# A change to a kernel

A Trainium2 kernel in Tile for eight cores. Each change is traced through the code before it is run; then its result is given, and at the end why.

## The inputs

From the reference program:

~~~python
kernel_name = 'mk_decoder_preln_d1_seqx_r8_1c11e7'
~~~

The reference program's inputs, by name, type and shape, before any split over the cores:

~~~text
x: bfloat16 [16, 256, 128]
ctx_1024: bfloat16 [16, 1601, 128]
L0_attn_Wqkv: bfloat16 [8, 24]
L0_attn_bqkv: bfloat16 [24]
L0_attn_Wr: bfloat16 [128, 128]
L0_attn_br: bfloat16 [128]
L0_xattn_W: bfloat16 [128, 128]
L0_xattn_b: bfloat16 [128]
L0_ffn_gate_w: bfloat16 [8, 128]
L0_ffn_gate_bias: bfloat16 [8]
L0_ffn_w1: bfloat16 [8, 256, 128]
L0_ffn_w2: bfloat16 [8, 128, 256]
L0_ffn_w3: bfloat16 [8, 256, 128]
L0_ffn_sw1: bfloat16 [256, 128]
L0_ffn_sw2: bfloat16 [128, 256]
L0_ffn_sw3: bfloat16 [256, 128]
~~~

## The kernel

This version passes the check below.

~~~python
import concourse.bass as bass
import concourse.tile as tile
from concourse import mybir
F32 = mybir.dt.float32
BF16 = mybir.dt.bfloat16
ALU = mybir.AluOpType
ACTF = mybir.ActivationFunctionType
AX = mybir.AxisListType
NB = 2
T = 512
M = 1601
NC_ = 13
LAST = 65
E = 8
EPS = 1e-5
def input_shard_spec():
    sh = (("core_a", "core_b", "hbm"), None, None)
    return {"x": sh, "ctx_1024": sh}
def dram(ap, offset, dims):
    return bass.AP(ap, offset, dims)
def kernel(tc, ins, outs):
    nc = tc.nc
    x, ctx = ins["x"], ins["ctx_1024"]
    Wqkv, bqkv, Wr, br = (ins["L0_attn_" + k] for k in ("Wqkv", "bqkv", "Wr", "br"))
    Wx, bx = ins["L0_xattn_W"], ins["L0_xattn_b"]
    gw, gb, w1, w2, w3, sw1, sw2, sw3 = (
        ins["L0_ffn_" + k] for k in ("gate_w", "gate_bias", "w1", "w2", "w3", "sw1", "sw2", "sw3"))
    out = outs[0]
    import contextlib
    with contextlib.ExitStack() as es:
        es.enter_context(tc.block(name="main", schedule_with_timeline_sim=True))
        cp = es.enter_context(tc.tile_pool(name="const", bufs=1))
        wk = es.enter_context(tc.tile_pool(name="work", bufs=2))
        p1 = es.enter_context(contextlib.ExitStack())
        ps_sc = p1.enter_context(tc.tile_pool(name="ps_sc", bufs=2, space=bass.MemoryType.PSUM))
        ps_t = p1.enter_context(tc.tile_pool(name="ps_t", bufs=2, space=bass.MemoryType.PSUM))
        ps_a = p1.enter_context(tc.tile_pool(name="ps_a", bufs=2, space=bass.MemoryType.PSUM))
        pools = {"sc": ps_sc, "t": ps_t, "a": ps_a}
        def sb(shape, dt, name):
            return cp.tile(shape, dt, name=name, tag=name)
        x_sb = sb([128, 4, 128], BF16, "x_sb")
        xv = x.rearrange("b (q p) d -> p (b q) d", p=128)
        nc.sync.dma_start(out=x_sb[:, 0:2, :], in_=xv[:, 0:2, :])
        wrep = sb([128, 24], BF16, "wrep")
        nc.scalar.dma_start(out=wrep[:], in_=dram(Wqkv, 0, [[0, 16], [24, 8], [1, 24]]))
        bq = sb([128, 2], BF16, "bq")
        nc.sync.dma_start(out=bq[:, 1:2], in_=dram(bqkv, 8, [[0, 16], [1, 8], [1, 1]]))
        nc.scalar.dma_start(out=bq[:, 0:1], in_=dram(bqkv, 0, [[0, 16], [1, 8], [1, 1]]))
        bv = sb([128, 8], BF16, "bv")
        nc.scalar.dma_start(out=bv[:], in_=dram(bqkv, 16, [[0, 128], [1, 8]]))
        nc.sync.dma_start(out=x_sb[:, 2:4, :], in_=xv[:, 2:4, :])
        wr = sb([128, 128], BF16, "wr")
        nc.sync.dma_start(out=wr[:], in_=Wr[:, :])
        brr = sb([128, 128], BF16, "brr")
        nc.vector.memset(brr[:], 0.0)
        nc.sync.dma_start(out=brr[0:1, :], in_=dram(br, 0, [[128, 1], [1, 128]]))
        bxc = sb([128, 1], BF16, "bxc")
        nc.sync.dma_start(out=bxc[:], in_=dram(bx, 0, [[1, 128], [1, 1]]))
        wxT = sb([128, 128], BF16, "wxT")
        nc.sync.dma_start_transpose(out=wxT[:], in_=Wx[:, :])
        gws = sb([8, 128], BF16, "gws")
        nc.sync.dma_start(out=gws[:], in_=gw[:, :])
        gbb = sb([128, 8], BF16, "gbb")
        nc.sync.dma_start(out=gbb[:], in_=dram(gb, 0, [[0, 128], [1, 8]]))
        ctx1 = [sb([128, NC_, 132], BF16, f"ctx1_{b}") for b in range(NB)]
        ctxT = [sb([128, NC_ * 128], BF16, f"ctxT{b}") for b in range(NB)]
        for b in range(NB):
            c = ctx1[b]
            nc.sync.dma_start_transpose(out=ctxT[b][:, 0:1600], in_=ctx[b, 0:1600, :])
            nc.sync.dma_start(out=ctxT[b][:, 1600:1601], in_=dram(ctx, (b * M + 1600) * 128, [[1, 128], [1, 1]]))
            nc.sync.dma_start(out=c[:, 0:12, 0:128],
                              in_=dram(ctx, b * M * 128, [[128, 128], [128 * 128, 12], [1, 128]]))
            nc.sync.dma_start(out=c[0:LAST, 12, 0:128],
                              in_=dram(ctx, (b * M + 1536) * 128, [[128, LAST], [1, 128]]))
        w1T = sb([128, 9, 256], BF16, "w1T")
        w3T = sb([128, 9, 256], BF16, "w3T")
        w2T = sb([128, 2, 9, 128], BF16, "w2T")
        for (dst, src, ssrc) in ((w1T, w1, sw1), (w3T, w3, sw3)):
            nc.sync.dma_start_transpose(out=dst[:, 0, :], in_=ssrc[:, :])
            nc.sync.dma_start_transpose(out=dst[:, 1:9, :].rearrange("p e i -> p (e i)"),
                                        in_=src.rearrange("e i d -> (e i) d"))
        for h in range(2):
            nc.sync.dma_start_transpose(out=w2T[:, h, 0, :], in_=sw2[:, h * 128:(h + 1) * 128])
            nc.sync.dma_start_transpose(out=w2T[:, h, 1:9, :].rearrange("p e d -> p (e d)"),
                                        in_=w2.rearrange("e d i -> (e d) i")[:, h * 128:(h + 1) * 128])
        wu = sb([128, 512], BF16, "wu")
        mhalf = sb([128, 4], F32, "mhalf")
        ident = sb([128, 128], BF16, "ident")
        hm = sb([128, 16], F32, "hm")
        bd = sb([128, 3, 16, 8], BF16, "bd")
        rm = sb([128, 4], F32, "rm")
        bqf = sb([128, 2], F32, "bqf")
        bxf = sb([128, 1], F32, "bxf")
        triu = sb([128, 128], BF16, "triu")
        tril = sb([128, 128], BF16, "tril")
        ones = sb([128, 128], BF16, "ones")
        v1 = sb([128, 4, 16, 9], BF16, "v1")
        perm = sb([128, 2, 2, 128], BF16, "perm")
        def const_first():
            nc.gpsimd.memset(mhalf[:], -0.5)
            nc.gpsimd.memset(hm[:], 1.0)
            nc.gpsimd.affine_select(out=hm[:], in_=hm[:], pattern=[[-8, 16]], compare_op=ALU.is_ge,
                                    fill=0.0, base=0, channel_multiplier=1)
            nc.gpsimd.affine_select(out=hm[:], in_=hm[:], pattern=[[8, 16]], compare_op=ALU.is_ge,
                                    fill=0.0, base=7, channel_multiplier=-1)
            nc.gpsimd.memset(ident[:], 1.0)
            nc.gpsimd.affine_select(out=ident[:], in_=ident[:], pattern=[[-1, 128]], compare_op=ALU.is_equal,
                                    fill=0.0, base=0, channel_multiplier=1)
            nc.gpsimd.memset(tril[:], 1.0)
            nc.gpsimd.affine_select(out=tril[:], in_=tril[:], pattern=[[1, 128]], compare_op=ALU.is_gt,
                                    fill=0.0, base=0, channel_multiplier=-1)
            nc.gpsimd.memset(v1[:, :, :, 8:9], 1.0)
        def const_more():
            nc.gpsimd.memset(ones[:], 1.0)
            nc.gpsimd.memset(triu[:], 1.0)
            nc.gpsimd.affine_select(out=triu[:], in_=triu[:], pattern=[[-1, 128]], compare_op=ALU.is_ge,
                                    fill=0.0, base=0, channel_multiplier=1)
        def const_last():
            for b in range(NB):
                nc.gpsimd.memset(ctx1[b][:, :, 128:129], 1.0)
                nc.gpsimd.memset(ctxT[b][:, M:], 0.0)
            nc.gpsimd.memset(perm[:], 1.0)
            nc.gpsimd.affine_select(out=perm[:], in_=perm[:], pattern=[[-1, 2], [128, 2], [-2, 128]], compare_op=ALU.is_equal,
                                    fill=0.0, base=0, channel_multiplier=1)
        vcopy = nc.vector.tensor_copy
        scopy = nc.scalar.copy
        def bd_build(q):
            nc.vector.tensor_tensor(out=bd[:, q],
                                    in0=wrep[:, q * 8:(q + 1) * 8].unsqueeze(1).to_broadcast([128, 16, 8]),
                                    in1=hm[:].unsqueeze(2).to_broadcast([128, 16, 8]), op=ALU.mult)
        def pst(shape, dt):
            return pools["t"].tile(shape, dt, name="pst", tag="pst")
        def psc():
            return pools["sc"].tile([128, 1024], F32, name="sc", tag="sc")
        def pacc(shape):
            return pools["a"].tile(shape, F32, name="pacc", tag="pacc")
        def ln_stats(xin, n, nm):
            st = wk.tile([128, n, 6], F32, name="st" + nm)
            mv = wk.tile([128, n, 2], F32, name="mv" + nm)
            rs = wk.tile([128, n, 1], F32, name="rs" + nm)
            for i in range(n):
                nc.vector.bn_stats(out=st[:, i, :], in_=xin[:, i, :])
            for i in range(n):
                nc.vector.bn_aggr(out=mv[:, i, :], in_=st[:, i, :])
            nc.vector.tensor_scalar(out=rs[:], in0=mv[:, :, 1:2], scalar1=EPS, scalar2=None, op0=ALU.add)
            nc.gpsimd.tensor_tensor(out=rs[:, :, 0], in0=rs[:, :, 0], in1=mhalf[:, 0:n], op=ALU.pow)
            return mv, rs
        def ln_apply(xin, xout, n, mv, rs):
            for i in range(n):
                nc.vector.tensor_scalar(out=xout[:, i, :], in0=xin[:, i, :], scalar1=mv[:, i, 0:1], scalar2=rs[:, i, :],
                                        op0=ALU.subtract, op1=ALU.mult)
        def layernorm(xin, xout, n, nm):
            ln_apply(xin, xout, n, *ln_stats(xin, n, nm))
        def transposes(dst, srcs, eng, pool):
            p = pool([128, 1024], BF16)
            w = 0
            for s in srcs:
                k = s.shape[0]
                nc.tensor.transpose(out=p[:, w:w + k], in_=s, identity=ident[0:k, 0:k])
                w += k
            eng(out=dst[:, 0:w], in_=p[:, 0:w])
        xn1 = sb([128, 4, 128], BF16, "xn1")
        xn1T = sb([128, T], BF16, "xn1T")
        qT = sb([128, T], BF16, "qT")
        kT = sb([128, T], BF16, "kT")
        kTm = sb([128, 4, T], BF16, "kTm")
        x1 = sb([128, 4, 128], F32, "x1")
        x2 = sb([128, 4, 128], F32, "x2")
        xn2T = sb([128, T], BF16, "xn2T")
        xn3T = sb([128, T], BF16, "xn3T")
        gwT = sb([128, 8], BF16, "gwT")
        def colsl(b):
            return slice(b * 256, b * 256 + 256)
        def sa_proj(b):
            cols = colsl(b)
            transposes(xn1T[:, cols], [xn1[:, 2 * b + i, :] for i in range(2)], vcopy, pst)
            p = pst([128, 512], F32)
            nc.tensor.matmul(p[:, 256:512], lhsT=bd[:, 1].rearrange("p h e -> p (h e)"), rhs=xn1T[:, cols],
                             start=True, stop=True, skip_group_check=True)
            nc.tensor.matmul(p[:, 0:256], lhsT=bd[:, 0].rearrange("p h e -> p (h e)"), rhs=xn1T[:, cols],
                             start=False, stop=True, skip_group_check=True)
            nc.vector.tensor_scalar(out=kT[:, cols], in0=p[:, 256:512], scalar1=bqf[:, 1:2], scalar2=None, op0=ALU.add)
            nc.scalar.activation(out=qT[:, cols], in_=p[:, 0:256], func=ACTF.Identity, bias=bqf[:, 0:1])
        def sa_mask(b, i):
            cols = colsl(b)
            nc.vector.tensor_scalar(out=kTm[:, i, cols], in0=kT[:, cols], scalar1=rm[:, i:i + 1], scalar2=None, op0=ALU.mult)
        def sa_v(b):
            pv = pst([128, 2, 128], F32)
            for i in range(2):
                t = 2 * b + i
                nc.tensor.matmul(pv[:, i, :], lhsT=xn1T[:, t * 128:(t + 1) * 128], rhs=bd[:, 2].rearrange("p h e -> p (h e)"),
                                 start=(i == 0), stop=True, skip_group_check=True)
            nc.vector.tensor_tensor(out=v1[:, 2 * b:2 * b + 2, :, 0:8], in0=pv[:].rearrange("p t (h e) -> p t h e", e=8),
                                    in1=bv[:].unsqueeze(1).unsqueeze(1).to_broadcast([128, 2, 16, 8]), op=ALU.add)
        po_sa = {}
        po_ca = {}
        def v_of(t):
            return v1[:, t].rearrange("p h e -> p (h e)")
        def sa_units(t):
            if t % 2:
                return [(t, a, c) for c in range(2) for a in range(2)]
            return [(t, a, None) for a in range(2)]
        def sa_heads(unit):
            t, a, c = unit
            b = t // 2
            for m in range(4):
                for n in range(2):
                    if c is None:
                        yield n * 512 + m * 128, m, 2 * a + n, 2 * b
                    else:
                        yield n * 512 + m * 128, 2 * c + m // 2, 2 * a + n, 2 * b + m % 2
        mask_turn = [0]
        def sa_S(unit):
            t, a, c = unit
            s = psc()
            for col, i, j, kb in sa_heads(unit):
                r = slice(32 * j, 32 * j + 32)
                nc.tensor.matmul(s[:, col:col + 128], lhsT=kTm[r, i, kb * 128:(kb + 1) * 128],
                                 rhs=qT[r, t * 128:(t + 1) * 128], start=(col % 512 == 0), stop=True, skip_group_check=True)
            pe = wk.tile([128, 1024], BF16, name="pexp", tag="pexp", bufs=4)
            nc.scalar.activation(out=pe[:], in_=s[:], func=ACTF.Exp, scale=float(8 ** -0.5))
            dg = pe[:].rearrange("p (m q) -> p m q", q=128)
            w = 8
            if c is not None:
                dg = dg[:, 1::2, :]
                w = 4
            if mask_turn[0] % 2 == 0:
                nc.vector.tensor_tensor(out=dg, in0=dg, in1=tril[:].unsqueeze(1).to_broadcast([128, w, 128]), op=ALU.mult)
            else:
                nc.gpsimd.affine_select(out=dg, in_=dg, pattern=[[0, w], [1, 128]],
                                        compare_op=ALU.is_gt, fill=0.0, base=0, channel_multiplier=-1)
            mask_turn[0] += 1
            return pe
        def sa_PV(unit, pe):
            t, a, c = unit
            b = t // 2
            if t not in po_sa:
                po_sa[t] = pacc([128, 512])
                po = po_sa[t]
                nc.tensor.matmul(po[:, 0:144], lhsT=triu[:], rhs=v_of(t), start=True, stop=False, skip_group_check=True)
                if t % 2 == 0:
                    nc.tensor.matmul(po[:, 0:144], lhsT=ones[:], rhs=v_of(t + 1), start=False, stop=False, skip_group_check=True)
            po = po_sa[t]
            for col, i, j, kb in sa_heads(unit):
                h = 4 * j + i
                hs = slice(9 * h, 9 * h + 9)
                nc.tensor.matmul(po[:, hs], lhsT=pe[:, col:col + 128], rhs=v_of(kb)[:, hs], start=False, stop=True,
                                 skip_group_check=True)
            nc.tensor.matmul(po[:, 256:512], lhsT=wu[:, 0:128], rhs=wu[:, 0:256], start=False, stop=True, skip_group_check=True)
        q2 = {}
        def chain_sa(t):
            tc_ = slice(t * 128, (t + 1) * 128)
            po3 = po_sa[t][:, 0:144].rearrange("p (h e) -> p h e", e=9)
            ri = wk.tile([128, 16, 1], F32, name="ri")
            nc.vector.reciprocal(out=ri[:], in_=po3[:, :, 8:9])
            on = wk.tile([128, 16, 8], BF16, name="on")
            nc.vector.tensor_tensor(out=on[:], in0=po3[:, :, 0:8], in1=ri[:].to_broadcast([128, 16, 8]), op=ALU.mult)
            oT = wk.tile([128, 128], BF16, name="oT")
            transposes(oT[:], [on[:].rearrange("p h e -> p (h e)")], vcopy, pst)
            x1p = pst([128, 1, 128], F32)
            nc.tensor.matmul(x1p[:, 0, :], lhsT=ident[:], rhs=x_sb[:, t, :], start=True, stop=False, skip_group_check=True)
            nc.tensor.matmul(x1p[:, 0, :], lhsT=ones[:], rhs=brr[:], start=False, stop=False, skip_group_check=True)
            nc.tensor.matmul(x1p[:, 0, :], lhsT=oT[:], rhs=wr[:], start=False, stop=True, skip_group_check=True)
            st = ln_stats(x1p, 1, "b")
            vcopy(out=x1[:, t, :], in_=x1p[:, 0, :])
            xn = wk.tile([128, 1, 128], BF16, name="xn2")
            ln_apply(x1[:, t:t + 1, :], xn[:], 1, *st)
            transposes(xn2T[:, tc_], [xn[:, 0, :]], vcopy, pst)
            p = pst([128, 128], F32)
            nc.tensor.matmul(p[:], lhsT=wxT[:], rhs=xn2T[:, tc_], start=True, stop=True)
            q2[t] = wk.tile([128, 128], BF16, name="q2", bufs=4)
            nc.vector.tensor_scalar(out=q2[t][:], in0=p[:], scalar1=bxf[:], scalar2=None, op0=ALU.add)
        def ca_units(t):
            return [(t, 0, 8), (t, 8, NC_)]
        def ca_S(unit):
            t, lo, hi = unit
            b = t // 2
            s = psc()
            for n, c in enumerate(range(lo, hi)):
                nc.tensor.matmul(s[:, n * 128:(n + 1) * 128], lhsT=ctxT[b][:, c * 128:(c + 1) * 128], rhs=q2[t][:],
                                 start=(n % 4 == 0), stop=True, skip_group_check=True)
            w = (hi - lo) * 128
            pe = wk.tile([128, 1024], BF16, name="pexp", tag="pexp", bufs=4)
            nc.scalar.activation(out=pe[:, 0:w], in_=s[:, 0:w], func=ACTF.Exp)
            return pe
        def ca_PV(unit, pe):
            t, lo, hi = unit
            b = t // 2
            if t not in po_ca:
                po_ca[t] = pacc([128, 132])
            po = po_ca[t]
            for n, c in enumerate(range(lo, hi)):
                k = 128 if c < 12 else LAST
                nc.tensor.matmul(po[:, 0:129], lhsT=pe[0:k, n * 128:(n + 1) * 128], rhs=ctx1[b][0:k, c, 0:129],
                                 start=(c == 0), stop=(c == NC_ - 1), skip_group_check=True)
        def chain_ca(t):
            po = po_ca[t]
            ri = wk.tile([128, 1], F32, name="ri2")
            nc.vector.reciprocal(out=ri[:], in_=po[:, 128:129])
            nc.vector.scalar_tensor_tensor(out=x2[:, t, :], in0=po[:, 0:128], scalar=ri[:],
                                           in1=x1[:, t, :], op0=ALU.mult, op1=ALU.add)
            xn = wk.tile([128, 1, 128], BF16, name="xn3")
            layernorm(x2[:, t:t + 1, :], xn[:], 1, "c")
            transposes(xn3T[:, t * 128:(t + 1) * 128], [xn[:, 0, :]], vcopy, pst)
        cb = sb([128, 4, 8], BF16, "cb")
        xe_t = [None, None]
        def gate(t, use_exp):
            pl = pst([128, 8], F32)
            nc.tensor.matmul(pl[:], lhsT=xn3T[:, t * 128:(t + 1) * 128], rhs=gwT[:], start=True, stop=True)
            S8 = [128, 8]
            mx = wk.tile([128, 1], F32, name="mx")
            ex = wk.tile(S8, F32, name="ex")
            sm = wk.tile([128, 1], F32, name="sm")
            if use_exp:
                nc.vector.tensor_reduce(out=mx[:], in_=pl[:], axis=AX.X, op=ALU.max, negate=True)
                nc.scalar.activation(out=ex[:], in_=pl[:], func=ACTF.Exp, bias=mx[:], accum_out=sm[:])
            else:
                nc.vector.tensor_reduce(out=mx[:], in_=pl[:], axis=AX.X, op=ALU.max)
                lg = wk.tile(S8, F32, name="lg")
                nc.vector.tensor_scalar(out=lg[:], in0=pl[:], scalar1=mx[:], scalar2=None, op0=ALU.subtract)
                th = wk.tile(S8, F32, name="th")
                nc.scalar.activation(out=th[:], in_=lg[:], func=ACTF.Tanh, scale=0.5)
                dn = wk.tile(S8, F32, name="dn")
                nc.vector.tensor_scalar(out=dn[:], in0=th[:], scalar1=-1.0, scalar2=1.0, op0=ALU.mult, op1=ALU.add)
                nc.vector.reciprocal(out=dn[:], in_=dn[:])
                nc.vector.scalar_tensor_tensor(out=ex[:], in0=th[:], scalar=1.0, in1=dn[:], op0=ALU.add, op1=ALU.mult)
                nc.vector.tensor_reduce(out=sm[:], in_=ex[:], axis=AX.X, op=ALU.add)
            bi = wk.tile(S8, F32, name="bi")
            nc.vector.scalar_tensor_tensor(out=bi[:], in0=gbb[:], scalar=sm[:], in1=ex[:], op0=ALU.mult, op1=ALU.add)
            rsm = wk.tile([128, 1], F32, name="rsm")
            nc.vector.reciprocal(out=rsm[:], in_=sm[:])
            m8 = wk.tile(S8, F32, name="m8")
            nc.vector.max(out=m8[:], in_=bi[:])
            scr = wk.tile(S8, F32, name="scr")
            nc.vector.tensor_scalar(out=scr[:], in0=ex[:], scalar1=rsm[:], scalar2=None, op0=ALU.mult)
            nc.vector.scalar_tensor_tensor(out=cb[:, t, :], in0=bi[:], scalar=m8[:, 1:2], in1=scr[:], op0=ALU.is_ge, op1=ALU.mult)
        def expand(b):
            cols = colsl(b)
            cbs = wk.tile([128, 8, 256], BF16, name="cbs")
            xe_t[b] = wk.tile([128, 8, 256], BF16, name="xe")
            for half in range(2):
                s = psc()
                for n in range(4):
                    e = 4 * half + n
                    for i in range(2):
                        nc.tensor.matmul(s[:, n * 256 + i * 128:n * 256 + (i + 1) * 128],
                                         lhsT=cb[:, 2 * b + i, e:e + 1].to_broadcast([128, 128]), rhs=ident[:],
                                         start=(n % 2 == 0 and i == 0), stop=True, skip_group_check=True)
                dst = cbs[:, 4 * half:4 * half + 4, :].rearrange("p e q -> p (e q)")
                (scopy if half == 0 else vcopy)(out=dst, in_=s[:])
                for n in range(0, 4, 2):
                    e = 4 * half + n
                    (nc.vector if half == 0 else nc.gpsimd).tensor_tensor(
                        out=xe_t[b][:, e:e + 2, :], in0=cbs[:, e:e + 2, :],
                        in1=xn3T[:, cols].unsqueeze(1).to_broadcast([128, 2, 256]), op=ALU.mult)
        yp = [None, None]
        hts = {}
        def ffn_h(b, e):
            cols = colsl(b)
            if (9 * b + e) % 3 == 2:
                g1, g3 = pst([128, 512], F32)[:], pst([128, 512], F32)[:]
            else:
                s = psc()
                g1, g3 = s[:, 0:512], s[:, 512:1024]
            xe = xn3T[:, cols] if e == 0 else xe_t[b][:, e - 1, :]
            for h in range(2):
                nc.tensor.matmul(g1[:, h * 256:(h + 1) * 256], lhsT=w1T[:, e, h * 128:(h + 1) * 128], rhs=xn3T[:, cols],
                                 start=(h == 0), stop=True, skip_group_check=True)
            for h in range(2):
                nc.tensor.matmul(g3[:, h * 256:(h + 1) * 256], lhsT=w3T[:, e, h * 128:(h + 1) * 128], rhs=xe,
                                 start=(h == 0), stop=True, skip_group_check=True)
            si = wk.tile([128, 512], BF16, name="si", bufs=3)
            nc.scalar.activation(out=si[:], in_=g1, func=ACTF.Silu)
            hT = wk.tile([128, 2, 256], BF16, name="hT", bufs=4)
            nc.vector.tensor_tensor(out=hT[:].rearrange("p h q -> p (h q)"), in0=si[:], in1=g3, op=ALU.mult)
            hts[b, e] = hT
        def residual_split(b):
            hl = wk.tile([128, 2, 2, 128], BF16, name="hl")
            xx = x2[:, 2 * b:2 * b + 2, :]
            nc.gpsimd.tensor_copy(out=hl[:, 0], in_=xx)
            nc.gpsimd.tensor_tensor(out=hl[:, 1], in0=xx, in1=hl[:, 0], op=ALU.subtract)
            return hl
        def ffn_y(b, e):
            hT = hts[b, e]
            if e == 0:
                yp[b] = pacc([128, 2, 128])
                hl = residual_split(b)
                for i in range(2):
                    for t in range(2):
                        for z in range(2):
                            nc.tensor.matmul(yp[b][:, i, :], lhsT=perm[:, i, t, :], rhs=hl[:, z, t, :],
                                             start=(i == 0 and t == 0 and z == 0), stop=False, skip_group_check=True)
            for h in range(2):
                for i in range(2):
                    nc.tensor.matmul(yp[b][:, i, :], lhsT=hT[:, h, i::2], rhs=w2T[:, h, e, :],
                                     start=False, stop=(e == 8 and h == 1), skip_group_check=True)
        yo = [sb([128, 2, 128], BF16, f"yo{b}") for b in range(NB)]
        def ffn_post(b):
            vcopy(out=yo[b][:], in_=yp[b][:])
        every = [sb([128, 8, 256], BF16, f"every{b}") for b in range(NB)]
        ov = out.rearrange("(r b) (p q) d -> b p r (q d)", r=8, q=2)
        def send(cc, b):
            cc.remote_dma_broadcast_einops(every[b][:], yo[b][:].rearrange("p a d -> p (a d)"),
                                           remote_sem=cc.sems[b], repeat="R p f -> S p R f")
        def recv(cc, b):
            cc.wait_inc(cc.sems[b], 16, acquire=[every[b][:]])
            nc.sync.dma_start(out=ov[b], in_=every[b][:])
        def small_prep():
            p = pst([128, 8], BF16)
            nc.tensor.transpose(out=p[:], in_=gws[:], identity=ident[0:8, 0:8])
            vcopy(out=gwT[:], in_=p[:])
        EN = mybir.EngineType
        warm = wk.tile([128, 1], F32, name="warm")
        with tc.manual_schedule(engines={EN.DVE, EN.Pool}):
            nc.vector.memset(wu[:], 0.0)
            nc.scalar.activation(out=warm[:], in_=wu[:, 0:1], func=ACTF.Exp)
            for r in range(4):
                p = psc()
                for z in range(2):
                    nc.tensor.matmul(p[:, z * 512:(z + 1) * 512], lhsT=wu[:, 0:128], rhs=wu[:], start=True, stop=True)
            const_first()
            x0, x1b = x_sb[:, 0:2, :], x_sb[:, 2:4, :]
            st0 = ln_stats(x0, 2, "a")
            nc.vector.tensor_reduce(out=rm[:], in_=hm[:].rearrange("p (j i) -> p i j", i=4), axis=AX.X, op=ALU.add)
            bd_build(1)
            bd_build(0)
            ln_apply(x0, xn1[:, 0:2, :], 2, *st0)
            const_more()
            nc.vector.tensor_copy(out=bqf[:], in_=bq[:])
            bd_build(2)
            sa_proj(0)
            sa_mask(0, 0)
            sa_mask(0, 1)
            sa_v(0)
            st1 = ln_stats(x1b, 2, "a")
            sa_mask(0, 2)
            sa_mask(0, 3)
            const_last()
            ln_apply(x1b, xn1[:, 2:4, :], 2, *st1)
            nc.vector.tensor_copy(out=bxf[:], in_=bxc[:])
        units = []
        for t in (1, 0, 3, 2):
            units += [("sa",) + u for u in sa_units(t)]
        for t in (1, 0, 3, 2):
            units += [("ca",) + u for u in ca_units(t)]
        pes = {}
        def front(k):
            st, u = units[k][0], units[k][1:]
            pes[k] = (sa_S if st == "sa" else ca_S)(u)
        def back(k):
            st, u = units[k][0], units[k][1:]
            (sa_PV if st == "sa" else ca_PV)(u, pes.pop(k))
            if k + 1 == len(units) or units[k + 1][:2] != units[k][:2]:
                if st == "sa":
                    chain_sa(u[0])
                else:
                    chain_ca(u[0])
                    if u[0] < 2:
                        gate(u[0], True)
                    if u[0] == 0:
                        expand(0)
        front(0)
        n = len(units)
        for k in range(n):
            if k == 1:
                sa_proj(1)
                for i in range(4):
                    sa_mask(1, i)
                sa_v(1)
            if k == 4:
                small_prep()
            if k >= 1:
                back(k - 1)
            if k + 1 < n:
                front(k + 1)
        back(n - 1)
        seq = [(0, e) for e in range(9)] + [(1, e) for e in range(9)]
        for k, (b, e) in enumerate(seq):
            ffn_h(b, e)
            if k == 6:
                for n, (u, v) in enumerate(((w1T[0:1, 8, 255:256], w3T[0:1, 8, 255:256]),
                                            (w2T[0:1, 0, 8, 127:128], w2T[0:1, 1, 8, 127:128]),
                                            (ctxT[0][0:1, 0:1], ctxT[1][0:1, 0:1]),
                                            (wxT[0:1, 0:1], hts[b, e - 2][0:1, 0, 0:1]))):
                    for z in range(2):
                        nc.gpsimd.tensor_tensor(out=every[z][0:1, 0, n:n + 1], in0=u, in1=v, op=ALU.mult)
                cc = es.enter_context(tc.collective(replica_groups=[list(range(8))], shared_outs=[e[:] for e in every], sems=2))
            if k >= 2:
                ffn_y(*seq[k - 2])
            if k == 2:
                gate(3, False)
                gate(2, False)
            if k == 9:
                expand(1)
            if k == 11:
                ffn_post(0)
                send(cc, 0)
        ffn_y(1, 7)
        ffn_y(1, 8)
        ffn_post(1)
        send(cc, 1)
        recv(cc, 0)
        recv(cc, 1)
~~~

## The check

Each version is built for the chip and then run in the instruction-level simulator with its race detector on. The run must end, and the outputs must be finite and agree with the reference within bounds. A version can fail by a data race, a semaphore race, a deadlock, NaN or inf, wrong values, a read of memory that it has not written, or a refusal by the build. The simulator fills memory that was never written with NaN and refuses most reads of bytes that still belong to an earlier tile. Tile gives a tile its slot at its first write; tiles of one tag take their slots in the order in which the code first writes them, while other ready work may be reordered; a deadlock over slots is found when the kernel is built. The race detector takes semaphore waits and drains, with what follows from them, as order. Queue order serves between TensorE's matmuls and transposes, except in the row-tile case below; on another engine it does not order a compute instruction's write after an earlier compute instruction's read, whatever the distance. It also counts as data races, when nothing orders them, two engines on one PSUM bank and 32-partition quadrant, reads included; two matmuls from different row tiles of one tiling mode into one bank and quadrant; and two Pool instructions in which different Q7 cores both read or both write the same 16 partitions, the cores being counted from each operand's start partition. A wait on an engine's compute instruction covers its earlier compute instructions. Most reads of SBUF or PSUM bytes last written under another tensor's name are refused, padding included.

## Change 1, to the kernel above

~~~diff
--- before.py
+++ after.py
@@ -109,8 +109,9 @@
             nc.gpsimd.memset(tril[:], 1.0)
             nc.gpsimd.affine_select(out=tril[:], in_=tril[:], pattern=[[1, 128]], compare_op=ALU.is_gt,
                                     fill=0.0, base=0, channel_multiplier=-1)
+            nc.gpsimd.memset(qTq[:], 0.0)
+        def const_more():
             nc.gpsimd.memset(v1[:, :, :, 8:9], 1.0)
-        def const_more():
             nc.gpsimd.memset(ones[:], 1.0)
             nc.gpsimd.memset(triu[:], 1.0)
             nc.gpsimd.affine_select(out=triu[:], in_=triu[:], pattern=[[-1, 128]], compare_op=ALU.is_ge,
@@ -164,6 +165,7 @@
         qT = sb([128, T], BF16, "qT")
         kT = sb([128, T], BF16, "kT")
         kTm = sb([128, 4, T], BF16, "kTm")
+        qTq = sb([128, 4, T], BF16, "qTq")
         x1 = sb([128, 4, 128], F32, "x1")
         x2 = sb([128, 4, 128], F32, "x2")
         xn2T = sb([128, T], BF16, "xn2T")
@@ -184,6 +186,11 @@
         def sa_mask(b, i):
             cols = colsl(b)
             nc.vector.tensor_scalar(out=kTm[:, i, cols], in0=kT[:, cols], scalar1=rm[:, i:i + 1], scalar2=None, op0=ALU.mult)
+        def sa_quad(b, eng):
+            cols = colsl(b)
+            for j in range(4):
+                r = slice(32 * j, 32 * j + 32)
+                eng(out=qTq[r, j, cols], in_=qT[r, cols])
         def sa_v(b):
             pv = pst([128, 2, 128], F32)
             for i in range(2):
@@ -197,33 +204,22 @@
         def v_of(t):
             return v1[:, t].rearrange("p h e -> p (h e)")
         def sa_units(t):
+            b = t // 2
             if t % 2:
-                return [(t, a, c) for c in range(2) for a in range(2)]
-            return [(t, a, None) for a in range(2)]
-        def sa_heads(unit):
-            t, a, c = unit
-            b = t // 2
-            for m in range(4):
-                for n in range(2):
-                    if c is None:
-                        yield n * 512 + m * 128, m, 2 * a + n, 2 * b
-                    else:
-                        yield n * 512 + m * 128, 2 * c + m // 2, 2 * a + n, 2 * b + m % 2
+                return [(t, ((i, 2 * b), (i, 2 * b + 1))) for i in range(4)]
+            return [(t, ((i, 2 * b), (i + 1, 2 * b))) for i in (0, 2)]
         mask_turn = [0]
         def sa_S(unit):
-            t, a, c = unit
+            t, parts = unit
             s = psc()
-            for col, i, j, kb in sa_heads(unit):
-                r = slice(32 * j, 32 * j + 32)
-                nc.tensor.matmul(s[:, col:col + 128], lhsT=kTm[r, i, kb * 128:(kb + 1) * 128],
-                                 rhs=qT[r, t * 128:(t + 1) * 128], start=(col % 512 == 0), stop=True, skip_group_check=True)
+            for n, (i, kb) in enumerate(parts):
+                nc.tensor.matmul(s[:, n * 512:(n + 1) * 512], lhsT=kTm[:, i, kb * 128:(kb + 1) * 128],
+                                 rhs=qTq[:, :, t * 128:(t + 1) * 128], start=True, stop=True)
             pe = wk.tile([128, 1024], BF16, name="pexp", tag="pexp", bufs=4)
             nc.scalar.activation(out=pe[:], in_=s[:], func=ACTF.Exp, scale=float(8 ** -0.5))
-            dg = pe[:].rearrange("p (m q) -> p m q", q=128)
-            w = 8
-            if c is not None:
-                dg = dg[:, 1::2, :]
-                w = 4
+            n0 = t % 2
+            w = 8 - 4 * n0
+            dg = pe[:, n0 * 512:].rearrange("p (m q) -> p m q", q=128)
             if mask_turn[0] % 2 == 0:
                 nc.vector.tensor_tensor(out=dg, in0=dg, in1=tril[:].unsqueeze(1).to_broadcast([128, w, 128]), op=ALU.mult)
             else:
@@ -232,25 +228,24 @@
             mask_turn[0] += 1
             return pe
         def sa_PV(unit, pe):
-            t, a, c = unit
-            b = t // 2
+            t, parts = unit
             if t not in po_sa:
-                po_sa[t] = pacc([128, 512])
+                po_sa[t] = pacc([128, 144])
                 po = po_sa[t]
-                nc.tensor.matmul(po[:, 0:144], lhsT=triu[:], rhs=v_of(t), start=True, stop=False, skip_group_check=True)
+                nc.tensor.matmul(po[:], lhsT=triu[:], rhs=v_of(t), start=True, stop=False, skip_group_check=True)
                 if t % 2 == 0:
-                    nc.tensor.matmul(po[:, 0:144], lhsT=ones[:], rhs=v_of(t + 1), start=False, stop=False, skip_group_check=True)
+                    nc.tensor.matmul(po[:], lhsT=ones[:], rhs=v_of(t + 1), start=False, stop=False, skip_group_check=True)
             po = po_sa[t]
-            for col, i, j, kb in sa_heads(unit):
-                h = 4 * j + i
-                hs = slice(9 * h, 9 * h + 9)
-                nc.tensor.matmul(po[:, hs], lhsT=pe[:, col:col + 128], rhs=v_of(kb)[:, hs], start=False, stop=True,
-                                 skip_group_check=True)
-            nc.tensor.matmul(po[:, 256:512], lhsT=wu[:, 0:128], rhs=wu[:, 0:256], start=False, stop=True, skip_group_check=True)
+            for n, (i, kb) in enumerate(parts):
+                for j in range(4):
+                    col = n * 512 + j * 128
+                    hs = slice(9 * (4 * j + i), 9 * (4 * j + i) + 9)
+                    nc.tensor.matmul(po[:, hs], lhsT=pe[:, col:col + 128], rhs=v_of(kb)[:, hs], start=False, stop=True,
+                                     skip_group_check=True)
         q2 = {}
         def chain_sa(t):
             tc_ = slice(t * 128, (t + 1) * 128)
-            po3 = po_sa[t][:, 0:144].rearrange("p (h e) -> p h e", e=9)
+            po3 = po_sa[t][:].rearrange("p (h e) -> p h e", e=9)
             ri = wk.tile([128, 16, 1], F32, name="ri")
             nc.vector.reciprocal(out=ri[:], in_=po3[:, :, 8:9])
             on = wk.tile([128, 16, 8], BF16, name="on")
@@ -430,9 +425,10 @@
             bd_build(2)
             sa_proj(0)
             sa_mask(0, 0)
+            sa_quad(0, nc.gpsimd.tensor_copy)
+            st1 = ln_stats(x1b, 2, "a")
             sa_mask(0, 1)
             sa_v(0)
-            st1 = ln_stats(x1b, 2, "a")
             sa_mask(0, 2)
             sa_mask(0, 3)
             const_last()
@@ -464,6 +460,7 @@
         for k in range(n):
             if k == 1:
                 sa_proj(1)
+                sa_quad(1, nc.gpsimd.tensor_copy)
                 for i in range(4):
                     sa_mask(1, i)
                 sa_v(1)
@@ -480,10 +477,10 @@
             if k == 6:
                 for n, (u, v) in enumerate(((w1T[0:1, 8, 255:256], w3T[0:1, 8, 255:256]),
                                             (w2T[0:1, 0, 8, 127:128], w2T[0:1, 1, 8, 127:128]),
-                                            (ctxT[0][0:1, 0:1], ctxT[1][0:1, 0:1]),
-                                            (wxT[0:1, 0:1], hts[b, e - 2][0:1, 0, 0:1]))):
+                                            (ctxT[0][0:1, 0:1], ctxT[1][0:1, 0:1]))):
                     for z in range(2):
-                        nc.gpsimd.tensor_tensor(out=every[z][0:1, 0, n:n + 1], in0=u, in1=v, op=ALU.mult)
+                        nc.gpsimd.scalar_tensor_tensor(out=every[z][0:1, 0, n:n + 1], in0=u, scalar=x2[0:1, 2, 0:1], in1=v,
+                                                       op0=ALU.mult, op1=ALU.mult)
                 cc = es.enter_context(tc.collective(replica_groups=[list(range(8))], shared_outs=[e[:] for e in every], sems=2))
             if k >= 2:
                 ffn_y(*seq[k - 2])
~~~

### Trace

1. Hunks in order.
 - `const_first`/`const_more`: a Pool memset of `qTq` is added, and the memset of `v1[:, :, :, 8:9]` moves from `const_first` to `const_more`.
 - Allocation: `qTq` [128, 4, 512] BF16, 4096 bytes per partition, own tag in `const`.
 - `sa_quad`: four copies, `qT[32j:32j+32, cols]` to `qTq[32j:32j+32, j, cols]`.
 - `sa_units`, `sa_S`: units become (i, kb) pairs, each one matmul over 128 rows into one bank; the diagonal slice of `pe` changes.
 - `sa_PV`, `chain_sa`: `po_sa` is 144 wide and the filler matmul is gone.
 - Prologue: `sa_quad(0, nc.gpsimd.tensor_copy)` after `sa_mask(0, 0)`, with `st1` moved earlier.
 - Unit loop: `sa_quad(1, nc.gpsimd.tensor_copy)` after `sa_proj(1)`.
 - k == 6: three products instead of four, now `scalar_tensor_tensor` with scalar `x2[0:1, 2, 0:1]`.

2. Is the score arithmetic the same? `hm[p, h]` is 1 where p // 8 == h, and `rm[p, i]` sums h = 4j + i over j, so `kTm[:, i]` keeps rows with (p // 8) % 4 == i. `qTq` holds rows 32j to 32j+31 in block j and zero elsewhere. The matmul `lhsT=kTm[:, i, kb...]`, `rhs=qTq[:, :, t...]` gives 4 × 128 = 512 columns, and column block j is head 4j + i. `sa_PV` takes `col = n * 512 + j * 128` with head `4 * j + i`, which agrees.

3. Units by hand. t = 1: i = 0..3, parts (i, 0), (i, 1); the diagonal is n = 1, and `pe[:, 512:]` with w = 4 masks it. t = 0: parts (0, 0), (1, 0), then (2, 0), (3, 0); both halves are diagonal, n0 = 0, w = 8. t = 3 uses kb = 2, 3, and t = 2 uses kb = 2. Every head is met once per key block. The count stays 4 + 2 + 4 + 2, so `back` closes each t as before.

4. PSUM. Each half of `s` is 512 fp32, one bank, with its own `start=True`; all matmuls span 128 rows, so no row-tile pairing remains. In `po_sa`, the `triu` matmul starts over all 144 columns and everything after it accumulates. `chain_sa` reads 0:144 only, so dropping the columns 256:512 leaves no unwritten read.

5. Are `qTq` and `v1` written before they are read? The memset covers all of `qTq`, the copies fill the diagonal blocks for both values of b, and the matmul for t reads columns written by `sa_quad(t // 2)`. The ones column of `v1` is still set in `const_more`, ahead of the first PV in code, and Tile tracks that dependency. The added 4 KiB is small against the allocations printed.

6. Could the new prologue order deadlock? On Pool the copies wait for `qT` from ScalarE, which waits for `sa_proj(0)` on TensorE, which waits for `xn1` and `bd` from earlier DVE work. That work needs `hm` and the first `pow`, both ahead of the copies on Pool. The second `pow` follows the copies, and DVE needs it only at `ln_apply(x1b, ...)`. No cycle is visible.

7. k == 6. `x2[:, 2, :]` is written by `chain_ca(2)`, the last unit's chain, before this loop. Its ancestors include `wxT` through `q2`, so the removed `wxT` product loses no completion for that tensor. All operands are in SBUF at partition 0, so the no-PSUM rule for Pool is met. The Trainium skill does not say whether Pool takes this exact opcode, so some refusal risk stays.

8. Now the Pool copies. `eng(out=qTq[r, j, cols], in_=qT[r, cols])` with r starting at 32, 64 and 96 puts Pool operands at a nonzero start partition. The other printed Pool operands all start at partition 0: the memsets, the selects, `pow`, the masks, the products in `expand`, `residual_split` and the k == 6 products. The check counts cores from each operand's start partition, so in the j = 1 copy core 0 reads and writes 32–47 and core 1 reads and writes 48–63. In an operand starting at 0 over 128 partitions, core 2 has 32–47 and core 3 has 48–63.

9. Do the four copies clash with each other? j = 0 has cores 0 and 1 on 0–31, j = 1 the same cores on 32–63, j = 2 on 64–95, j = 3 on 96–127. No 16-partition group is used by two different cores among them, so they do not clash.

10. Do they clash with the `qTq` memset, where core 2 wrote 32–47? That memset precedes the first `pow` on Pool. DVE's `ln_apply(x0, ...)` waits on that `pow`, and a wait covers earlier instructions of the engine. From there the chain runs through `xn1`, the transposes, the projection and `qT` back to the copy, so this pair is ordered.

11. What about `const_more`? It issues the `v1` memset, `ones` memset, `triu` memset and `triu` select after that `pow`. `qT` depends on none of them: `bd`, `xn1`, `bqf` and `ident` come from elsewhere. The select reads and writes partitions 32–47 with core 2, and the j = 1 copy reads and writes them with core 0. The Trainium skill's GPSIMD page says consecutive Pool instructions are no barrier: each core begins the next once its own share is finished. Without a wait between the two, core 0 may therefore be in the j = 1 copy while core 2 is still in the select. The tensors differ, so no dataflow dependency asks Tile for a wait.

12. What about the instructions after the copies? The `pow` of `st1` waits on DVE statistics of `x1b`, which do not depend on the copies. Its core 2 reads and writes 32–47 with no data dependency ordering it after core 0's copy. The `const_last` memsets of `ctx1` and `ctxT` follow and have no dependency on the copies either. The first later consumer of `qTq` is the score matmul, and these instructions do not wait for it. `manual_schedule` fixes Pool's issue order here, so the adjacency is not left to the scheduler.

13. Could the rule require the same bytes? It names two Pool instructions whose different cores both read, or both write, the same 16 partitions. Two reads of the same bytes would not conflict as data, so the clause is about the partitions, and the bytes can belong to different tensors. The pairs with the select and the `pow` in steps 11 and 12 meet it in both forms, those with the memsets only as writes. The same applies to `sa_quad(1)` among the Pool masks of `pexp`, though there the neighbours depend on the schedule.

14. Weighing. The arithmetic, slots, PSUM groups and initial writes hold. The Pool copies at start partitions 32, 64 and 96 move 16-partition groups to cores 0 and 1 beside full-width Pool work that no data dependency separates, in a fixed order, so the finding does not depend on timing. The opcode at k == 6 is a weaker risk of refusal. The forecast is a data race, expected first between a `sa_quad(0)` copy with j ≥ 1 and the `const_more` instructions before it or the `pow` and memsets after it.

Verdict before the run: it fails with a data race (chance of passing: 24 in 100).

### Result

The version was refused by the build.

~~~text
ValueError: I-980: Engine Pool is invalid for TensorScalarPtr instruction. Must be DVE. A scalar_tensor_tensor runs only on the Vector engine (DVE), and the compiler refuses the program. Use nc.vector.scalar_tensor_tensor
~~~

## Trying a fix

Step 7 names this risk: `TensorScalarPtr` in the message is the k == 6 `scalar_tensor_tensor` on Pool, and the repair gives it to DVE, keeping the `x2` scalar. The refusal hides the pairs of steps 11 and 12, so both `sa_quad` calls move to `vcopy` too.

~~~diff
--- before.py
+++ after.py
@@ -426,5 +426,5 @@
             sa_proj(0)
             sa_mask(0, 0)
-            sa_quad(0, nc.gpsimd.tensor_copy)
+            sa_quad(0, vcopy)
             st1 = ln_stats(x1b, 2, "a")
             sa_mask(0, 1)
@@ -461,5 +461,5 @@
             if k == 1:
                 sa_proj(1)
-                sa_quad(1, nc.gpsimd.tensor_copy)
+                sa_quad(1, vcopy)
                 for i in range(4):
                     sa_mask(1, i)
@@ -480,5 +480,5 @@
                                             (ctxT[0][0:1, 0:1], ctxT[1][0:1, 0:1]))):
                     for z in range(2):
-                        nc.gpsimd.scalar_tensor_tensor(out=every[z][0:1, 0, n:n + 1], in0=u, scalar=x2[0:1, 2, 0:1], in1=v,
+                        nc.vector.scalar_tensor_tensor(out=every[z][0:1, 0, n:n + 1], in0=u, scalar=x2[0:1, 2, 0:1], in1=v,
                                                        op0=ALU.mult, op1=ALU.mult)
                 cc = es.enter_context(tc.collective(replica_groups=[list(range(8))], shared_outs=[e[:] for e in every], sems=2))
~~~

DVE accepts the opcode, and all its operands lie in SBUF at partition 0. No Pool operand then starts at 32, 64 or 96, so core numbering agrees everywhere. The DVE copies wait for `qT`, which needs only earlier DVE work, so no cycle forms. The `every` writes still precede the collective through the buffers. The remaining risk is the order between the collective's start and other work, now that the products sit on DVE and the `hts` operand is gone. Chance of passing: 80 in 100.

The patched version passed the check.

The build now accepts the kernel and the check passes, so moving the six `k == 6` products to DVE cures the refusal. This gives up the placement on Pool of those products and of the eight `sa_quad` copies. The pass does not show that the copies' move was needed, nor that there was a hidden race. "needs only earlier DVE work" is false: `qT` also needs TensorE, ScalarE and Pool, whose `hm` and `pow` results feed it. The patched version was not run on a chip.

## Why change 1 failed

The deciding rule comes from the build's message: a `scalar_tensor_tensor` runs only on the Vector engine. The call form settles it, and no operand value, semaphore or schedule enters. Before the change this place held `nc.gpsimd.tensor_tensor`, an opcode that the build accepts on Pool, and the `scalar_tensor_tensor` calls printed there were all on `nc.vector`.

On a chip. The build refuses this version, so no program exists and nothing reaches a chip.

The trace in hindsight. Step 7 reached the place and left the opcode open as a risk of refusal. It checked memory and start partition, but not which engine may run the instruction. The printed code gave a sign: `chain_ca` and `gate` issue `scalar_tensor_tensor` through `nc.vector`, while the replaced line was a plain `tensor_tensor`. Step 14 then ranked this below the race, although a build refusal precedes any simulated race.

The forecast of a data race in steps 11 to 14 is not borne out. The failing version never reached the simulator, and the patched version has no Pool copies in `sa_quad`. The trace took it that no wait separates the pairs and, in step 13, that the rule covers different tensors. Neither run tests these assumptions. The hazard between Q7 cores itself stands.

To carry over. When a change swaps the operation of an instruction on Pool, check first that Pool accepts that opcode: `scalar_tensor_tensor` is refused there, while `tensor_tensor` and `tensor_copy` were built in this kernel.
